# A change to a kernel

A Trainium2 kernel in raw Bass. Each change is traced through the code before it is run; then its result is given, and at the end why.

## The inputs

From the reference program:

~~~python
kernel_name = 'mk_adj_resnorm_d1_adj_r2_240e25'
_drawn_inputs = setup_inputs
def setup_inputs(seed: int=0):
    np.random.seed(seed)
    _w = jnp.asarray
    def _rec_inputs():
        import jax
        import jax.numpy as jnp
        _gk = jax.random.key(seed)
        x = -0.0002928 + 1 * jax.random.normal(jax.random.fold_in(_gk, 1), (3327, 512), jnp.float32)
        _w = (1.0 + jnp.arange(3327, dtype=jnp.float32)) ** (-0.5)
        _w = _w / _w.mean()
        _pij = jnp.clip(0.00120228 * _w[:, None] * _w[None, :], 0.0, 1.0)
        _a = jax.random.uniform(jax.random.fold_in(_gk, 2), (3327, 3327)) < _pij
        _af = _a.astype(jnp.float32)
        adj = _af
        return (x, adj)
    x, adj = _rec_inputs()
    def _L0_gnn_setup():
        import jax, jax.numpy as jnp
        import numpy as np
        import math
        SENT_DIM = 512
        N_SENT = 2048
        key = jax.random.key(seed)
        ks = jax.random.split(key, 8)
        D = SENT_DIM
        s = 1.0 / math.sqrt(D)
        return {'sent_embed': jax.random.normal(ks[0], (N_SENT, D), dtype=jnp.float32), 'adj_tensor': jax.random.randint(ks[1], (N_SENT, N_SENT), 0, 2).astype(jnp.float32), 'W_q': jax.random.uniform(ks[2], (D, D), jnp.float32, -s, s), 'b_q': jax.random.uniform(ks[3], (D,), jnp.float32, -s, s), 'W_k': jax.random.uniform(ks[4], (D, D), jnp.float32, -s, s), 'b_k': jax.random.uniform(ks[5], (D,), jnp.float32, -s, s), 'W_v': jax.random.uniform(ks[6], (D, D), jnp.float32, -s, s), 'b_v': jax.random.uniform(ks[7], (D,), jnp.float32, -s, s)}
    _L0_gnn_all = _L0_gnn_setup()
    _L0_gnn_in = {k: v for k, v in _L0_gnn_all.items() if k in ('W_q', 'b_q', 'W_k', 'b_k', 'W_v', 'b_v')}
    del _L0_gnn_all
    return {'x': x, 'adj': adj, 'L0_gnn_W_q': _L0_gnn_in['W_q'], 'L0_gnn_b_q': _L0_gnn_in['b_q'], 'L0_gnn_W_k': _L0_gnn_in['W_k'], 'L0_gnn_b_k': _L0_gnn_in['b_k'], 'L0_gnn_W_v': _L0_gnn_in['W_v'], 'L0_gnn_b_v': _L0_gnn_in['b_v']}
def setup_inputs(seed=0):
    import zlib
    import numpy as np
    out = dict(_drawn_inputs(seed))
    spreads = {}
    factors = {'L0_gnn_b_q': 28.826, 'L0_gnn_b_k': 64.0, 'L0_gnn_b_v': 3.276}
    for name, (base, spread) in spreads.items():
        noise = np.random.default_rng([zlib.crc32(name.encode()), seed]).standard_normal(out[name].shape)
        drawn = base * np.exp(spread * noise) if base else spread * noise
        out[name] = jnp.asarray(drawn.astype(out[name].dtype))
    for name, factor in factors.items():
        out[name] = (out[name] * factor).astype(out[name].dtype)
    return out
~~~

## The kernel

This version passes the check below.

~~~python
import math
import concourse.bass as bass
from concourse import mybir
from contextlib import ExitStack
P = 128
def graph_attention_kernel(nc, x, adj, w_q, b_q, w_k, b_k, w_v, b_v, out):
    f32, f16, u32 = mybir.dt.float32, mybir.dt.float16, mybir.dt.uint32
    ALU, ACT, AX = mybir.AluOpType, mybir.ActivationFunctionType, mybir.AxisListType
    N, D = x.shape
    KD = D // P
    TILES = -(-N // P)
    LAST_ROWS = N - (TILES - 1) * P
    PAIRS = TILES // 2
    NP = TILES * P
    BLK = 512
    BLOCKS = -(-N // BLK)
    width = [min(BLK, N - b * BLK) for b in range(BLOCKS)]
    chunks = [-(-w // P) for w in width]
    NB = BLOCKS * BLK
    STEPS = 2 * BLOCKS
    LAG_V = 2 * BLOCKS
    LAG_E, LAG_T = BLOCKS, BLOCKS + 1
    SOFTMAX = [tuple(range(b, min(b + 2, BLOCKS))) for b in range(0, BLOCKS, 2)]
    Q = 32
    QUADS = P // Q
    GROUPS = [(0, BLOCKS // 2 + 1), (BLOCKS // 2 + 1, BLOCKS)]
    MOVED = 16 * QUADS * QUADS
    LAG_N = LAG_V + BLOCKS
    G_STEP = BLOCKS + 1
    assert TILES % 2 == 0 and BLOCKS % 2 == 1 and D == BLK
    WV_SCALE, V_SCALE, A_SCALE, G_SCALE = 2.0 ** 8, 2.0 ** 4, 2.0 ** 10, 2.0 ** 4
    FILL = 10000.0
    KAPPA = 1.0 / (math.sqrt(D) * FILL * G_SCALE)
    P_SHIFT = 13 * math.log(2.0)
    EPS = 1e-5
    ctx = ExitStack()
    with ctx:
        def sbuf(name, shape, dt):
            return ctx.enter_context(nc.sbuf_tensor(name, shape, dt))
        def sem(name):
            return ctx.enter_context(nc.semaphore(name))
        xT = sbuf("xT", [P, KD, 2, NP], f16)
        V = sbuf("V", [P, TILES, 2, D], f16)
        A = sbuf("A", [P, KD, 2, D], f16)
        r_all = sbuf("r_all", [P, TILES], f32)
        bv_rows = sbuf("bv_rows", [P, D], f32)
        identity = sbuf("identity", [P, P], f32)
        g_bias = sbuf("g_bias", [P, KD], f32)
        minus_half = sbuf("minus_half", [P, 1], f32)
        adj_t = [sbuf(f"adj_t{i}", [P, N], f32) for i in range(2)]
        probs = [sbuf(f"probs{i}", [P, NB], f32) for i in range(2)]
        x_in = [sbuf(f"x_in{i}", [P, D], f32) for i in range(2)]
        y = [sbuf(f"y{i}", [P, D], f32) for i in range(2)]
        G = [sbuf(f"G{i}", [P, KD, 2, P], f16) for i in range(2)]
        exp_bias = [sbuf(f"exp_bias{i}", [P, 1], f32) for i in range(2)]
        sums = [sbuf(f"sums{i}", [P, BLOCKS], f32) for i in range(2)]
        pairs = [sbuf(f"pairs{i}", [P, BLK, 2], f16) for i in range(2)]
        pairs_last = sbuf("pairs_last", [P, BLK, 2], f16)
        pT = sbuf("pT", [P, NB, 2], f16)
        g_full = sbuf("g_full", [P, KD, P], f32)
        mins = sbuf("mins", [P, BLOCKS], f32)
        lowest = sbuf("lowest", [P, 1], f32)
        total = sbuf("total", [P, 1], f32)
        inverse = sbuf("inverse", [P, 1], f32)
        row_sum = sbuf("row_sum", [P, 1], f32)
        minus_mean = sbuf("minus_mean", [P, 1], f32)
        square_sum = sbuf("square_sum", [P, 1], f32)
        eps = sbuf("eps", [P, 1], f32)
        var_eps = sbuf("var_eps", [P, 1], f32)
        rstd = sbuf("rstd", [P, 1], f32)
        bq_cols = sbuf("bq_cols", [P, KD], f32)
        bk_cols = sbuf("bk_cols", [P, KD], f32)
        c_rows = sbuf("c_rows", [P, D], f32)
        c_bias = sbuf("c_bias", [P, 1], f32)
        r_part = [sbuf(f"r_part{i}", [P, 1], f32) for i in range(2)]
        wv_in = adj_t[0][:, 0:KD * D].rearrange("p (k n) -> p k n", k=KD)
        wk_in = adj_t[1][:, 0:KD * D].rearrange("p (k n) -> p k n", k=KD)
        wq_in = probs[0][:, 0:KD * D].rearrange("p (k n) -> p k n", k=KD)
        bk_rows = pairs[0][:, :, :].rearrange("p n h -> p (n h)").bitcast(f32).rearrange(
            "p (k n) -> p k n", k=KD)
        WvT = probs[1][:, 0:KD * D].bitcast(f16).rearrange("p (k h n) -> p k h n", k=KD, h=2)
        bank = [ctx.enter_context(nc.psum_tensor(f"bank{i}", [P, BLK], f32)) for i in range(8)]
        score_bank, t_bank, o_bank, g_bank = bank[0:2], bank[2:4], bank[4:6], bank[6:8]
        squares = t_bank[0]
        w_bank = score_bank + g_bank
        wq_loaded, wk_loaded, biases_loaded = (sem(n) for n in ("wq_loaded", "wk_loaded", "biases_loaded"))
        wv_loaded = [sem(f"wv_loaded{m}") for m in range(KD)]
        x_loaded = [sem(f"x_loaded{i}") for i in range(2)]
        adj_loaded = [sem(f"adj_loaded{i}") for i in range(2)]
        stored = [sem(f"stored{i}") for i in range(2)]
        identity_ready, bk_rows_ready, wv_transposed, wvT_high, wvT_low, c_product, c_ready = (sem(n) for n in (
            "identity_ready", "bk_rows_ready", "wv_transposed", "wvT_high", "wvT_low", "c_product", "c_ready"))
        x_transposed, xT_high, xT_low, r_dot, r_ready, v_product, v_high, v_low = (sem(n) for n in (
            "x_transposed", "xT_high", "xT_low", "r_dot", "r_ready", "v_product", "v_high", "v_low"))
        a_product, a_high, a_low, g_bias_product, g_bias_ready = (sem(n) for n in (
            "a_product", "a_high", "a_low", "g_bias_product", "g_bias_ready"))
        g_product, g_full_ready, g_high, g_low = (sem(n) for n in ("g_product", "g_full_ready", "g_high", "g_low"))
        adj_scaled, scores_ready, scores_taken, filled, block_min, tile_min, bias_ready = (sem(n) for n in (
            "adj_scaled", "scores_ready", "scores_taken", "filled", "block_min", "tile_min", "bias_ready"))
        probs_ready, pair_high, pair_low, pairs_turned = (sem(n) for n in (
            "probs_ready", "pair_high", "pair_low", "pairs_turned"))
        group_turned = [sem(f"group_turned{g}") for g in range(len(GROUPS))]
        pT_free = [sem(f"pT_free{g}") for g in range(len(GROUPS))]
        squares_moved = [sem(f"squares_moved{g}") for g in range(len(GROUPS))]
        sums_taken, total_ready, inverse_ready, out_taken, resid_added = (sem(n) for n in (
            "sums_taken", "total_ready", "inverse_ready", "out_taken", "resid_added"))
        mean_ready, squares_ready, var_ready, rstd_ready, y_ready = (sem(n) for n in (
            "mean_ready", "squares_ready", "var_ready", "rstd_ready", "y_ready"))
        A_ORDER = [*range(1, KD), 0]
        block = ctx.enter_context(nc.Block())
        def wait(engine, semaphore, value):
            if not isinstance(value, int) or value > 0:
                engine.wait_ge(semaphore, value)
        def tile_of(p, j, lag):
            back = j - lag
            q, rest = divmod(back, STEPS)
            odd, b = divmod(rest, BLOCKS)
            if isinstance(p, int) and p + q < 0:
                return None, odd, b
            return 2 * (p + q) + odd, odd, b
        def pairs_of(odd, b):
            return pairs_last if b == BLOCKS - 1 else pairs[(odd + b) % 2]
        def softmax_blocks(p, j, lag):
            t, odd, i = tile_of(p, j, lag)
            return t, odd, SOFTMAX[i] if exists(t) and i < len(SOFTMAX) else ()
        def exists(t):
            return t is not None and (not isinstance(t, int) or t < TILES)
        @block.sync
        def _(sp):
            def load_x(t, odd, rows, free_after):
                for semaphore, count in free_after:
                    wait(sp, semaphore, count)
                sp.dma_start(x_in[odd][0:rows, :], x[bass.ds(t * P, rows), :]).then_inc(x_loaded[odd], 16)
            def rows_of(t):
                return LAST_ROWS if isinstance(t, int) and t == TILES - 1 else P
            def load_chunk(c, odd):
                load_x(c, odd, rows_of(c), [(x_transposed, c - 1), (r_dot, c - 1)])
            def weights(w):
                return w.rearrange("(k p) n -> p k n", p=P)
            for m in range(KD):
                sp.dma_start(wv_in[:, m, :], w_v[m * P:(m + 1) * P, :]).then_inc(wv_loaded[m], 16)
            load_chunk(0, 0)
            sp.dma_start(bq_cols[:, :], b_q.rearrange("(k p) -> p k", p=P),
                         allow_slow_non_contiguous=True).then_inc(biases_loaded, 16)
            sp.dma_start(bk_cols[:, :], b_k.rearrange("(k p) -> p k", p=P),
                         allow_slow_non_contiguous=True).then_inc(biases_loaded, 16)
            sp.dma_start(wq_in, weights(w_q)).then_inc(wq_loaded, 16)
            load_chunk(1, 1)
            sp.dma_start(bv_rows[:, :], b_v.rearrange("(a n) -> a n", a=1).broadcast_to([P, D])
                         ).then_inc(biases_loaded, 16)
            load_chunk(2, 0)
            load_chunk(3, 1)
            sp.dma_start(wk_in, weights(w_k)).then_inc(wk_loaded, 16)
            with sp.Fori(2, PAIRS - 1) as p:
                load_chunk(2 * p, 0)
                load_chunk(2 * p + 1, 1)
            load_chunk(TILES - 2, 0)
            load_chunk(TILES - 1, 1)
            def load_adj(t, odd):
                rows = rows_of(t)
                wait(sp, scores_taken, BLOCKS * (t - 1))
                sp.dma_start(adj_t[odd][0:rows, 0:N], adj[bass.ds(t * P, rows), :]).then_inc(adj_loaded[odd], 16)
            def load_residual(t, odd):
                free = [(resid_added, t - 1)]
                if isinstance(t, int) and t < 2:
                    free = [(x_transposed, TILES), (r_dot, TILES)]
                load_x(t, odd, rows_of(t), free)
            def store(t, odd):
                rows = rows_of(t)
                wait(sp, y_ready, t + 1)
                sp.dma_start(out[bass.ds(t * P, rows), :], y[odd][0:rows, :]).then_inc(stored[odd], 16)
            def move_squares(t, odd, g):
                first, end = GROUPS[g]
                n = BLK // QUADS
                sp.wait_ge(group_turned[g], t + 1)
                sp.wait_ge(pT_free[g], t + 1)
                cols = slice(first * BLK, end * BLK)
                turned = probs[odd][:, cols].rearrange("p (b n) -> p b n", n=BLK)
                moved = pT[:, cols, :].rearrange("p n h -> p (n h)").bitcast(f32).rearrange("p (b n) -> p b n", n=BLK)
                for i in range(QUADS):
                    for j in range(QUADS):
                        sp.dma_start(moved[j * Q:(j + 1) * Q, :, i * n:(i + 1) * n],
                                     turned[i * Q:(i + 1) * Q, :, j * n:(j + 1) * n]).then_inc(squares_moved[g], 16)
            def sp_step(p, j):
                t, odd, b = tile_of(p, j, BLOCKS)
                if exists(t) and b == 0 and (not isinstance(t, int) or t + 2 < TILES):
                    load_adj(t + 2, odd)
                t, odd, blocks = softmax_blocks(p, j, LAG_T)
                for g, (_, end) in enumerate(GROUPS):
                    if end - 1 in blocks:
                        move_squares(t, odd, g)
                t, odd, b = tile_of(p, j, LAG_N)
                if exists(t) and b == 3:
                    store(t, odd)
                    if not isinstance(t, int) or t + 2 < TILES:
                        load_residual(t + 2, odd)
            sp.wait_ge(wv_transposed, KD)
            load_adj(0, 0)
            load_residual(0, 0)
            load_residual(1, 1)
            sp.wait_ge(a_product, KD)
            sp.wait_ge(g_bias_product, 1)
            load_adj(1, 1)
            for free in pT_free:
                sp.sem_inc(free, 1)
            for p in range(2):
                for j in range(STEPS):
                    sp_step(p, j)
            with sp.Fori(2, PAIRS - 1) as p:
                for j in range(STEPS):
                    sp_step(p, j)
            for p in range(PAIRS - 1, PAIRS + 2):
                for j in range(STEPS):
                    sp_step(p, j)
            for odd in range(2):
                sp.wait_ge(stored[odd], 16 * PAIRS)
        @block.gpsimd
        def _(pool):
            nc.gpsimd.memset(identity[:, :], 0.0).then_inc(identity_ready, 1)
            nc.gpsimd.memset(minus_half[:, :], -0.5).then_inc(identity_ready, 1)
            nc.gpsimd.memset(eps[:, :], EPS).then_inc(identity_ready, 1)
            pool.wait_ge(identity_ready, 3)
            nc.gpsimd.affine_select(out=identity[:, :], in_=identity[:, :], compare_op=ALU.not_equal, fill=1.0,
                                    base=0, pattern=[[-1, P]], channel_multiplier=1).then_inc(identity_ready, 1)
            with pool.Fori(0, TILES) as t:
                pool.wait_ge(var_ready, t + 1)
                nc.gpsimd.tensor_tensor(rstd[:, :], var_eps[:, :], minus_half[:, :], ALU.pow).then_inc(rstd_ready, 1)
        @block.scalar
        def _(act):
            def copy(dst, src, scale=1.0):
                return nc.scalar.activation(dst, src, ACT.Copy, scale=scale)
            for k in range(KD):
                act.wait_ge(wv_transposed, k + 1)
                copy(WvT[:, k, 0, :], w_bank[k][:, :], WV_SCALE).then_inc(wvT_high, 1)
            def take_transposed_x(c, odd):
                act.wait_ge(x_transposed, c + 1)
                copy(xT[:, :, 0, bass.ds(c * P, P)], t_bank[odd][:, :].rearrange("p (k n) -> p k n", k=KD)
                     ).then_inc(xT_high, 1)
            def finish_r(c, odd):
                act.wait_ge(r_dot, c + 1)
                nc.scalar.activation(r_all[:, bass.ds(c, 1)], r_part[odd][:, :], ACT.Identity,
                                     bias=c_bias[:, :]).then_inc(r_ready, 1)
            def take_v(c, odd):
                act.wait_ge(v_product, c + 1)
                copy(V[:, bass.ds(c, 1), 0, :].rearrange("p a n -> p (a n)"), o_bank[odd][:, :], V_SCALE / WV_SCALE
                     ).then_inc(v_high, 1)
            def prepare_pair(p):
                for odd in range(2):
                    c = 2 * p + odd
                    if not isinstance(p, int) or c + 1 < TILES:
                        take_transposed_x(c + 1, 1 - odd)
                        finish_r(c + 1, 1 - odd)
                    take_v(c, odd)
            for c in range(2):
                take_transposed_x(c, c)
            take_v(0, 0)
            act.wait_ge(c_product, 1)
            copy(c_rows[:, :], g_bank[0][:, :], G_SCALE).then_inc(c_ready, 1)
            copy(c_bias[:, :], g_bank[1][:, 0:1], G_SCALE).then_inc(c_ready, 1)
            act.wait_ge(c_ready, 2)
            for c in range(2):
                finish_r(c, c)
            take_transposed_x(2, 0)
            finish_r(2, 0)
            take_v(1, 1)
            with act.Fori(1, PAIRS - 1) as p:
                prepare_pair(p)
            act.wait_ge(g_bias_product, 1)
            copy(g_bias[:, :], w_bank[0][:, 0:KD], G_SCALE).then_inc(g_bias_ready, 1)
            for k in A_ORDER:
                act.wait_ge(a_product, A_ORDER.index(k) + 1)
                copy(A[:, k, 0, :], w_bank[k][:, :], A_SCALE).then_inc(a_high, 1)
            act.wait_ge(g_bias_ready, 1)
            def take_g(p, odd):
                t = 2 * p + odd
                act.wait_ge(g_product, p + 1)
                wait(act, g_low, t)
                if odd:
                    wait(act, scores_ready, STEPS * p)
                for k in range(KD):
                    col = (k % 2) * 2 * P + odd * P
                    nc.scalar.activation(g_full[:, k, :], g_bank[k // 2][:, col:col + P], ACT.Identity,
                                         bias=g_bias[:, k:k + 1], scale=G_SCALE / A_SCALE).then_inc(g_full_ready, 1)
                act.wait_ge(g_full_ready, KD * (t + 1))
                copy(G[odd][:, :, 0, :], g_full[:, :, :]).then_inc(g_high, 1)
            def scale_adj(t, odd, b):
                if b == 0:
                    act.wait_ge(adj_loaded[odd], 8 * (t - odd) + 16)
                cols = slice(b * BLK, b * BLK + width[b])
                copy(adj_t[odd][:, cols], adj_t[odd][:, cols], KAPPA).then_inc(adj_scaled, 1)
            def exponentials(t, odd, b):
                if b == 0:
                    act.wait_ge(bias_ready, t + 1)
                    wait(act, sums_taken, t - 1)
                cols = slice(b * BLK, b * BLK + width[b])
                nc.scalar.activation(probs[odd][:, cols], probs[odd][:, cols], ACT.Exp, bias=exp_bias[odd][:, :],
                                     scale=-FILL, accum_out=sums[odd][:, b:b + 1]).then_inc(probs_ready, 1)
            def high_halves(t, odd, b):
                u = BLOCKS * t + b
                act.wait_ge(probs_ready, u + 1)
                wait(act, pairs_turned, u - 1)
                copy(pairs_of(odd, b)[:, 0:width[b], 0], probs[odd][:, b * BLK:b * BLK + width[b]]
                     ).then_inc(pair_high, 1)
            def square(t, odd):
                act.wait_ge(mean_ready, t + 1)
                nc.scalar.activation(squares[:, :], y[odd][:, :], ACT.Square, bias=minus_mean[:, :],
                                     accum_out=square_sum[:, :]).then_inc(squares_ready, 1)
                act.wait_ge(squares_ready, t + 1)
                nc.scalar.activation(var_eps[:, :], square_sum[:, :], ACT.Identity, scale=1.0 / D, bias=eps[:, :]
                                     ).then_inc(var_ready, 1)
            take_transposed_x(TILES - 1, 1)
            finish_r(TILES - 1, 1)
            take_v(TILES - 2, 0)
            take_g(0, 0)
            take_g(0, 1)
            take_v(TILES - 1, 1)
            for b in range(BLOCKS):
                scale_adj(0, 0, b)
            def act_step(p, j):
                if j == 1 and not (isinstance(p, int) and (p == 0 or p >= PAIRS)):
                    take_g(p, 1)
                t, odd, blocks = softmax_blocks(p, j, LAG_E)
                for b in blocks:
                    exponentials(t, odd, b)
                for b in blocks:
                    high_halves(t, odd, b)
                t, odd, b = tile_of(p, j, -BLOCKS)
                if exists(t):
                    scale_adj(t, odd, b)
                t, odd, b = tile_of(p, j, LAG_N)
                if exists(t) and b == 1:
                    square(t, odd)
                if j == G_STEP + 1 and not (isinstance(p, int) and p + 1 >= PAIRS):
                    take_g(p + 1, 0)
            for p in range(2):
                for j in range(STEPS):
                    act_step(p, j)
            with act.Fori(2, PAIRS - 1) as p:
                for j in range(STEPS):
                    act_step(p, j)
            for p in range(PAIRS - 1, PAIRS + 2):
                for j in range(STEPS):
                    act_step(p, j)
        @block.vector
        def _(dve):
            nc.vector.memset(bk_rows[:, :, :], 1.0).then_inc(bk_rows_ready, 1)
            nc.vector.memset(pairs_last[:, width[-1]:, :], 0.0)
            dve.wait_ge(bk_rows_ready, 1)
            dve.wait_ge(biases_loaded, 48)
            for k in range(KD):
                nc.vector.tensor_scalar(bk_rows[:, k, :], bk_rows[:, k, :], bk_cols[:, k:k + 1], None, ALU.mult
                                        ).then_inc(bk_rows_ready, 1)
            for k in range(KD):
                dve.wait_ge(wvT_high, k + 1)
                nc.vector.scalar_tensor_tensor(out=WvT[:, k, 1, :], in0=w_bank[k][:, :], scalar=WV_SCALE,
                                               in1=WvT[:, k, 0, :], op0=ALU.mult, op1=ALU.subtract
                                               ).then_inc(wvT_low, 1)
            def take_transposed_x(c, odd):
                dve.wait_ge(xT_high, c + 1)
                nc.vector.tensor_tensor(xT[:, :, 1, bass.ds(c * P, P)],
                                        t_bank[odd][:, :].rearrange("p (k n) -> p k n", k=KD),
                                        xT[:, :, 0, bass.ds(c * P, P)], ALU.subtract).then_inc(xT_low, 1)
            def dot_r(c, odd):
                wait(dve, r_ready, c - 1)
                dve.wait_ge(x_loaded[odd], 8 * (c - odd) + 16)
                nc.vector.tensor_tensor_reduce(out=y[odd][:, :], in0=x_in[odd][:, :], in1=c_rows[:, :], scale=1.0,
                                               scalar=0.0, op0=ALU.mult, op1=ALU.add, accum_out=r_part[odd][:, :]
                                               ).then_inc(r_dot, 1)
            def take_v(c, odd):
                dve.wait_ge(v_high, c + 1)
                row = bass.ds(c, 1)
                nc.vector.scalar_tensor_tensor(out=V[:, row, 1, :].rearrange("p a n -> p (a n)"),
                                               in0=o_bank[odd][:, :], scalar=V_SCALE / WV_SCALE,
                                               in1=V[:, row, 0, :].rearrange("p a n -> p (a n)"),
                                               op0=ALU.mult, op1=ALU.subtract).then_inc(v_low, 1)
            def prepare_pair(p):
                for odd in range(2):
                    c = 2 * p + odd
                    if not isinstance(p, int) or c + 1 < TILES:
                        take_transposed_x(c + 1, 1 - odd)
                        dot_r(c + 1, 1 - odd)
                    take_v(c, odd)
            for c in range(2):
                take_transposed_x(c, c)
            take_v(0, 0)
            dve.wait_ge(c_ready, 2)
            for c in range(2):
                dot_r(c, c)
            take_transposed_x(2, 0)
            dot_r(2, 0)
            take_v(1, 1)
            with dve.Fori(1, PAIRS - 1) as p:
                prepare_pair(p)
            for k in A_ORDER:
                dve.wait_ge(a_high, A_ORDER.index(k) + 1)
                nc.vector.scalar_tensor_tensor(out=A[:, k, 1, :], in0=w_bank[k][:, :], scalar=A_SCALE,
                                               in1=A[:, k, 0, :], op0=ALU.mult, op1=ALU.subtract).then_inc(a_low, 1)
            def take_g(t, odd):
                dve.wait_ge(g_high, t + 1)
                nc.vector.tensor_tensor(G[odd][:, :, 1, :], g_full[:, :, :], G[odd][:, :, 0, :], ALU.subtract
                                        ).then_inc(g_low, 1)
            def fill_scores(t, odd, b):
                s = BLOCKS * t + b
                w = width[b]
                cols = slice(b * BLK, b * BLK + w)
                dve.wait_ge(scores_ready, s + 1)
                dve.wait_ge(adj_scaled, s + 1)
                for g, (first, _) in enumerate(GROUPS):
                    if b == first:
                        wait(dve, squares_moved[g], MOVED * (t - 1))
                u = probs[odd][:, cols]
                nc.vector.scalar_tensor_tensor(out=u, in0=score_bank[(odd + b) % 2][:, 0:w],
                                               scalar=r_all[:, bass.ds(t, 1)], in1=adj_t[odd][:, cols],
                                               op0=ALU.add, op1=ALU.mult).then_inc(scores_taken, 1)
                dve.wait_ge(scores_taken, s + 1)
                nc.vector.scalar_tensor_tensor(out=u, in0=u, scalar=0.0, in1=u, op0=ALU.is_equal,
                                               op1=ALU.subtract).then_inc(filled, 1)
            def minimum(t, odd, b):
                s = BLOCKS * t + b
                cols = slice(b * BLK, b * BLK + width[b])
                dve.wait_ge(filled, s + 1)
                nc.vector.tensor_reduce(mins[:, b:b + 1], probs[odd][:, cols], axis=AX.X, op=ALU.min
                                        ).then_inc(block_min, 1)
                if b == BLOCKS - 1:
                    dve.wait_ge(block_min, s + 1)
                    nc.vector.tensor_reduce(lowest[:, :], mins[:, :], axis=AX.X, op=ALU.min).then_inc(tile_min, 1)
                    dve.wait_ge(tile_min, t + 1)
                    nc.vector.tensor_scalar(exp_bias[odd][:, :], lowest[:, :], FILL, P_SHIFT, ALU.mult, ALU.add
                                            ).then_inc(bias_ready, 1)
            def low_halves(t, odd, b):
                dve.wait_ge(pair_high, BLOCKS * t + b + 1)
                own = pairs_of(odd, b)
                nc.vector.tensor_tensor(own[:, 0:width[b], 1], probs[odd][:, b * BLK:b * BLK + width[b]],
                                        own[:, 0:width[b], 0], ALU.subtract).then_inc(pair_low, 1)
            def turn_squares(t, odd, b):
                dve.wait_ge(pair_low, BLOCKS * t + b + 1)
                words = pairs_of(odd, b)[:, :, :].rearrange("p n h -> p (n h)").bitcast(u32)
                turned = probs[odd][:, b * BLK:(b + 1) * BLK].bitcast(u32)
                nc.vector.transpose(turned.rearrange("p (q n c) -> p c q n", q=QUADS, n=Q),
                                    words.rearrange("p (c q n) -> p c q n", q=QUADS, n=Q)).then_inc(pairs_turned, 1)
                for g, (_, end) in enumerate(GROUPS):
                    if b == end - 1:
                        dve.wait_ge(pairs_turned, BLOCKS * t + end)
                        dve.sem_inc(group_turned[g], 1)
            def finish_tile(t, odd):
                dve.wait_ge(probs_ready, BLOCKS * (t + 1))
                nc.vector.tensor_reduce(total[:, :], sums[odd][:, :], axis=AX.X, op=ALU.add).then_inc(sums_taken, 1)
                dve.wait_ge(sums_taken, t + 1)
                nc.vector.tensor_scalar(total[:, :], total[:, :], V_SCALE, None, ALU.mult).then_inc(total_ready, 1)
                dve.wait_ge(total_ready, t + 1)
                nc.vector.reciprocal(inverse[:, :], total[:, :]).then_inc(inverse_ready, 1)
                dve.wait_ge(inverse_ready, t + 1)
                dve.wait_ge(pT_free[-1], t + 2)
                wait(dve, stored[odd], 8 * (t - odd))
                nc.vector.scalar_tensor_tensor(out=y[odd][:, :], in0=o_bank[odd][:, :], scalar=inverse[:, :],
                                               in1=bv_rows[:, :], op0=ALU.mult, op1=ALU.add).then_inc(out_taken, 1)
                dve.wait_ge(out_taken, t + 1)
                dve.wait_ge(x_loaded[odd], 16 * PAIRS + 8 * (t - odd) + 16)
                nc.vector.scalar_tensor_tensor(out=y[odd][:, :], in0=y[odd][:, :], scalar=0.0, in1=x_in[odd][:, :],
                                               op0=ALU.max, op1=ALU.add, accum_out=row_sum[:, :]).then_inc(resid_added, 1)
                dve.wait_ge(resid_added, t + 1)
                nc.vector.tensor_scalar(minus_mean[:, :], row_sum[:, :], -1.0 / D, None, ALU.mult
                                        ).then_inc(mean_ready, 1)
            def normalise(t, odd):
                dve.wait_ge(rstd_ready, t + 1)
                nc.vector.tensor_scalar(y[odd][:, :], y[odd][:, :], minus_mean[:, :], rstd[:, :], ALU.add,
                                        ALU.mult).then_inc(y_ready, 1)
            take_transposed_x(TILES - 1, 1)
            dot_r(TILES - 1, 1)
            take_v(TILES - 2, 0)
            take_g(0, 0)
            take_g(1, 1)
            take_v(TILES - 1, 1)
            dve.wait_ge(r_ready, TILES)
            def dve_step(p, j):
                now, odd, b = tile_of(p, j, 0)
                if exists(now):
                    fill_scores(now, odd, b)
                before, odd_before, blocks = softmax_blocks(p, j, LAG_T)
                for b_before in blocks:
                    low_halves(before, odd_before, b_before)
                for b_before in blocks:
                    turn_squares(before, odd_before, b_before)
                if exists(now):
                    minimum(now, odd, b)
                if j == 1 and not (isinstance(p, int) and (p == 0 or p >= PAIRS)):
                    take_g(2 * p + 1, 1)
                if j == G_STEP + 1 and not (isinstance(p, int) and p + 1 >= PAIRS):
                    take_g(2 * p + 2, 0)
                t, odd, b = tile_of(p, j, LAG_N)
                if exists(t) and b == 0:
                    finish_tile(t, odd)
                if exists(t) and b == 2:
                    normalise(t, odd)
            for p in range(2):
                for j in range(STEPS):
                    dve_step(p, j)
            with dve.Fori(2, PAIRS - 1) as p:
                for j in range(STEPS):
                    dve_step(p, j)
            for p in range(PAIRS - 1, PAIRS + 2):
                for j in range(STEPS):
                    dve_step(p, j)
        @block.tensor
        def _(pe):
            def product(dst, lhs, rhs, n, j):
                nc.tensor.matmul(dst, lhs[0], rhs[0], start=(j == 0), stop=False)
                nc.tensor.matmul(dst, lhs[0], rhs[1], start=False, stop=False)
                return nc.tensor.matmul(dst, lhs[1], rhs[0], start=False, stop=(j == n - 1))
            pe.wait_ge(identity_ready, 4)
            for m in range(KD):
                pe.wait_ge(wv_loaded[m], 16)
                for k in range(KD):
                    last = nc.tensor.transpose(w_bank[k][:, m * P:(m + 1) * P], wv_in[:, m, k * P:(k + 1) * P],
                                               identity[:, :])
                    if m == KD - 1:
                        last.then_inc(wv_transposed, 1)
            def transpose_x(c, odd):
                pe.wait_ge(x_loaded[odd], 8 * (c - odd) + 16)
                wait(pe, xT_low, c - 1)
                for k in range(KD):
                    last = nc.tensor.transpose(t_bank[odd][:, k * P:(k + 1) * P], x_in[odd][:, k * P:(k + 1) * P],
                                               identity[:, :])
                last.then_inc(x_transposed, 1)
            def v_rows(c, odd):
                pe.wait_ge(xT_low, c + 1)
                if isinstance(c, int) and c == 0:
                    pe.wait_ge(wvT_low, KD)
                wait(pe, v_low, c - 1)
                nodes = bass.ds(c * P, P)
                for k in range(KD):
                    last = product(o_bank[odd][:, :], (xT[:, k, 0, nodes], xT[:, k, 1, nodes]),
                                   (WvT[:, k, 0, :], WvT[:, k, 1, :]), KD, k)
                last.then_inc(v_product, 1)
            def prepare_pair(p):
                for odd in range(2):
                    c = 2 * p + odd
                    if not isinstance(p, int) or c + 1 < TILES:
                        transpose_x(c + 1, 1 - odd)
                    v_rows(c, odd)
            for c in range(2):
                transpose_x(c, c)
            v_rows(0, 0)
            pe.wait_ge(wq_loaded, 16)
            pe.wait_ge(bk_rows_ready, 1 + KD)
            for k in range(KD):
                nc.tensor.matmul(g_bank[0][:, :], bk_rows[:, k, :], wq_in[:, k, :], start=(k == 0), stop=(k == KD - 1))
            for k in range(KD):
                last = nc.tensor.matmul(g_bank[1][:, 0:1], bk_rows[:, k, :], bq_cols[:, k:k + 1], start=(k == 0),
                                        stop=(k == KD - 1))
            last.then_inc(c_product, 1)
            transpose_x(2, 0)
            v_rows(1, 1)
            with pe.Fori(1, PAIRS - 1) as p:
                prepare_pair(p)
            pe.wait_ge(wk_loaded, 16)
            pe.wait_ge(c_ready, 2)
            for m in range(KD):
                for k in range(KD):
                    last = nc.tensor.matmul(w_bank[0][:, m:m + 1], wk_in[:, k, m * P:(m + 1) * P], bq_cols[:, k:k + 1],
                                            start=(k == 0), stop=(k == KD - 1))
            last.then_inc(g_bias_product, 1)
            for m in A_ORDER:
                if m == 0:
                    pe.wait_ge(g_bias_ready, 1)
                for k in range(KD):
                    last = nc.tensor.matmul(w_bank[m][:, :], wq_in[:, k, m * P:(m + 1) * P], wk_in[:, k, :],
                                            start=(k == 0), stop=(k == KD - 1))
                last.then_inc(a_product, 1)
            def g_columns(p):
                nodes = bass.ds(p * 2 * P, 2 * P)
                for m in range(KD):
                    cols = slice((m % 2) * 2 * P, (m % 2 + 1) * 2 * P)
                    for k in range(KD):
                        at = slice(m * P, (m + 1) * P)
                        last = product(g_bank[m // 2][:, cols], (A[:, k, 0, at], A[:, k, 1, at]),
                                       (xT[:, k, 0, nodes], xT[:, k, 1, nodes]), KD, k)
                last.then_inc(g_product, 1)
            def scores(t, odd, b):
                s = BLOCKS * t + b
                if b == 0:
                    pe.wait_ge(g_low, t + 1)
                wait(pe, scores_taken, s - 1)
                nodes = slice(b * BLK, b * BLK + width[b])
                for k in range(KD):
                    last = product(score_bank[(odd + b) % 2][:, 0:width[b]], (G[odd][:, k, 0, :], G[odd][:, k, 1, :]),
                                   (xT[:, k, 0, nodes], xT[:, k, 1, nodes]), KD, k)
                last.then_inc(scores_ready, 1)
            def times_v(t, odd, b):
                for g, (first, _) in enumerate(GROUPS):
                    if b == first:
                        pe.wait_ge(squares_moved[g], MOVED * (t + 1))
                if b == 0:
                    wait(pe, out_taken, t - 1)
                if b == 0 and isinstance(t, int) and t == 0:
                    pe.wait_ge(v_low, TILES)
                high, low = (pT[:, b * BLK:(b + 1) * BLK, h].rearrange("p (i c) -> p c i", i=P) for h in range(2))
                for i in range(chunks[b]):
                    c = b * (BLK // P) + i
                    last = product(o_bank[odd][:, :], (high[:, i, :], low[:, i, :]),
                                   (V[:, c, 0, :], V[:, c, 1, :]), TILES, c)
                for g, (_, end) in enumerate(GROUPS):
                    if b == end - 1:
                        last.then_inc(pT_free[g], 1)
            transpose_x(TILES - 1, 1)
            v_rows(TILES - 2, 0)
            pe.wait_ge(a_low, KD)
            g_columns(0)
            v_rows(TILES - 1, 1)
            def pe_step(p, j):
                t, odd, b = tile_of(p, j, 0)
                if exists(t):
                    scores(t, odd, b)
                if j == G_STEP and not (isinstance(p, int) and p + 1 >= PAIRS):
                    g_columns(p + 1)
                t, odd, b = tile_of(p, j, LAG_V)
                if exists(t):
                    times_v(t, odd, b)
            for p in range(2):
                for j in range(STEPS):
                    pe_step(p, j)
            with pe.Fori(2, PAIRS - 1) as p:
                for j in range(STEPS):
                    pe_step(p, j)
            for p in range(PAIRS - 1, PAIRS + 2):
                for j in range(STEPS):
                    pe_step(p, j)
_INS = ['x', 'adj', 'L0_gnn_W_q', 'L0_gnn_b_q', 'L0_gnn_W_k', 'L0_gnn_b_k', 'L0_gnn_W_v', 'L0_gnn_b_v']
_OUTS = [((3327, 512), 'float32')]
def kernel(**inputs):
    import numpy as _np
    import concourse.bacc as _bacc
    from concourse import mybir as _mybir
    from concourse.bass_utils import run_bass_kernel_spmd as _run
    nc = _bacc.Bacc("TRN2", target_bir_lowering=False, num_devices=1)
    arrays, args = {}, []
    for name in _INS:
        a = _np.ascontiguousarray(inputs[name])
        arrays[f"in_{name}_dram"] = a
        args.append(nc.dram_tensor(f"in_{name}_dram", a.shape, _mybir.dt.from_np(a.dtype), kind="ExternalInput").ap())
    for i, (shape, dtype) in enumerate(_OUTS):
        dt = _mybir.dt.from_np(_np.dtype(dtype))
        args.append(nc.dram_tensor(f"out_{i}_dram", shape, dt, kind="ExternalOutput").ap())
    graph_attention_kernel(nc, *args)
    r = _run(nc, [arrays], core_ids=[0])
    got = tuple(r.results[0][f"out_{i}_dram"] for i in range(len(_OUTS)))
    return got[0]
~~~

## The check

Each version is built for the chip and then run in the instruction-level simulator with its race detector on. The run must end, and the outputs must be finite and agree with the reference within bounds. A version can fail by a data race, a semaphore race, a deadlock, NaN or inf, wrong values, a read of memory that it has not written, or a refusal by the build. The simulator fills memory that was never written with NaN and refuses most reads of bytes that still belong to an earlier tile.

## Change 1, to the kernel above

~~~diff
--- before.py
+++ after.py
@@ -26,7 +26,7 @@
     GROUPS = [(0, BLOCKS // 2 + 1), (BLOCKS // 2 + 1, BLOCKS)]
     MOVED = 16 * QUADS * QUADS
     LAG_N = LAG_V + BLOCKS
-    G_STEP = BLOCKS + 1
+    G_STEP, G_EVEN_STEP, G_ODD_STEP = BLOCKS + 4, BLOCKS + 5, 5
     assert TILES % 2 == 0 and BLOCKS % 2 == 1 and D == BLK
     WV_SCALE, V_SCALE, A_SCALE, G_SCALE = 2.0 ** 8, 2.0 ** 4, 2.0 ** 10, 2.0 ** 4
     FILL = 10000.0
@@ -83,7 +83,8 @@
         score_bank, t_bank, o_bank, g_bank = bank[0:2], bank[2:4], bank[4:6], bank[6:8]
         squares = t_bank[0]
         w_bank = score_bank + g_bank
-        wq_loaded, wk_loaded, biases_loaded = (sem(n) for n in ("wq_loaded", "wk_loaded", "biases_loaded"))
+        wk_loaded, biases_loaded, bv_loaded = (sem(n) for n in ("wk_loaded", "biases_loaded", "bv_loaded"))
+        wq_loaded = [sem(f"wq_loaded{m}") for m in range(KD)]
         wv_loaded = [sem(f"wv_loaded{m}") for m in range(KD)]
         x_loaded = [sem(f"x_loaded{i}") for i in range(2)]
         adj_loaded = [sem(f"adj_loaded{i}") for i in range(2)]
@@ -137,17 +138,18 @@
                 load_x(c, odd, rows_of(c), [(x_transposed, c - 1), (r_dot, c - 1)])
             def weights(w):
                 return w.rearrange("(k p) n -> p k n", p=P)
+            sp.dma_start(bk_cols[:, :], b_k.rearrange("(k p) -> p k", p=P),
+                         allow_slow_non_contiguous=True).then_inc(biases_loaded, 16)
+            sp.dma_start(bq_cols[:, :], b_q.rearrange("(k p) -> p k", p=P),
+                         allow_slow_non_contiguous=True).then_inc(biases_loaded, 16)
+            load_chunk(0, 0)
+            load_chunk(1, 1)
+            for m in range(KD):
+                sp.dma_start(wq_in[:, m, :], w_q[m * P:(m + 1) * P, :]).then_inc(wq_loaded[m], 16)
             for m in range(KD):
                 sp.dma_start(wv_in[:, m, :], w_v[m * P:(m + 1) * P, :]).then_inc(wv_loaded[m], 16)
-            load_chunk(0, 0)
-            sp.dma_start(bq_cols[:, :], b_q.rearrange("(k p) -> p k", p=P),
-                         allow_slow_non_contiguous=True).then_inc(biases_loaded, 16)
-            sp.dma_start(bk_cols[:, :], b_k.rearrange("(k p) -> p k", p=P),
-                         allow_slow_non_contiguous=True).then_inc(biases_loaded, 16)
-            sp.dma_start(wq_in, weights(w_q)).then_inc(wq_loaded, 16)
-            load_chunk(1, 1)
             sp.dma_start(bv_rows[:, :], b_v.rearrange("(a n) -> a n", a=1).broadcast_to([P, D])
-                         ).then_inc(biases_loaded, 16)
+                         ).then_inc(bv_loaded, 16)
             load_chunk(2, 0)
             load_chunk(3, 1)
             sp.dma_start(wk_in, weights(w_k)).then_inc(wk_loaded, 16)
@@ -229,9 +231,6 @@
         def _(act):
             def copy(dst, src, scale=1.0):
                 return nc.scalar.activation(dst, src, ACT.Copy, scale=scale)
-            for k in range(KD):
-                act.wait_ge(wv_transposed, k + 1)
-                copy(WvT[:, k, 0, :], w_bank[k][:, :], WV_SCALE).then_inc(wvT_high, 1)
             def take_transposed_x(c, odd):
                 act.wait_ge(x_transposed, c + 1)
                 copy(xT[:, :, 0, bass.ds(c * P, P)], t_bank[odd][:, :].rearrange("p (k n) -> p k n", k=KD)
@@ -247,22 +246,22 @@
             def prepare_pair(p):
                 for odd in range(2):
                     c = 2 * p + odd
-                    if not isinstance(p, int) or c + 1 < TILES:
+                    if not isinstance(c, int) or c > 0:
                         take_transposed_x(c + 1, 1 - odd)
                         finish_r(c + 1, 1 - odd)
                     take_v(c, odd)
             for c in range(2):
                 take_transposed_x(c, c)
-            take_v(0, 0)
             act.wait_ge(c_product, 1)
-            copy(c_rows[:, :], g_bank[0][:, :], G_SCALE).then_inc(c_ready, 1)
-            copy(c_bias[:, :], g_bank[1][:, 0:1], G_SCALE).then_inc(c_ready, 1)
+            copy(c_rows[:, :], o_bank[0][:, :], G_SCALE).then_inc(c_ready, 1)
+            copy(c_bias[:, :], o_bank[1][:, 0:1], G_SCALE).then_inc(c_ready, 1)
             act.wait_ge(c_ready, 2)
             for c in range(2):
                 finish_r(c, c)
-            take_transposed_x(2, 0)
-            finish_r(2, 0)
-            take_v(1, 1)
+            for k in range(KD):
+                act.wait_ge(wv_transposed, k + 1)
+                copy(WvT[:, k, 0, :], w_bank[k][:, :], WV_SCALE).then_inc(wvT_high, 1)
+            prepare_pair(0)
             with act.Fori(1, PAIRS - 1) as p:
                 prepare_pair(p)
             act.wait_ge(g_bias_product, 1)
@@ -317,7 +316,7 @@
             for b in range(BLOCKS):
                 scale_adj(0, 0, b)
             def act_step(p, j):
-                if j == 1 and not (isinstance(p, int) and (p == 0 or p >= PAIRS)):
+                if j == G_ODD_STEP and not (isinstance(p, int) and (p == 0 or p >= PAIRS)):
                     take_g(p, 1)
                 t, odd, blocks = softmax_blocks(p, j, LAG_E)
                 for b in blocks:
@@ -330,7 +329,7 @@
                 t, odd, b = tile_of(p, j, LAG_N)
                 if exists(t) and b == 1:
                     square(t, odd)
-                if j == G_STEP + 1 and not (isinstance(p, int) and p + 1 >= PAIRS):
+                if j == G_EVEN_STEP and not (isinstance(p, int) and p + 1 >= PAIRS):
                     take_g(p + 1, 0)
             for p in range(2):
                 for j in range(STEPS):
@@ -346,15 +345,10 @@
             nc.vector.memset(bk_rows[:, :, :], 1.0).then_inc(bk_rows_ready, 1)
             nc.vector.memset(pairs_last[:, width[-1]:, :], 0.0)
             dve.wait_ge(bk_rows_ready, 1)
-            dve.wait_ge(biases_loaded, 48)
+            dve.wait_ge(biases_loaded, 32)
             for k in range(KD):
                 nc.vector.tensor_scalar(bk_rows[:, k, :], bk_rows[:, k, :], bk_cols[:, k:k + 1], None, ALU.mult
                                         ).then_inc(bk_rows_ready, 1)
-            for k in range(KD):
-                dve.wait_ge(wvT_high, k + 1)
-                nc.vector.scalar_tensor_tensor(out=WvT[:, k, 1, :], in0=w_bank[k][:, :], scalar=WV_SCALE,
-                                               in1=WvT[:, k, 0, :], op0=ALU.mult, op1=ALU.subtract
-                                               ).then_inc(wvT_low, 1)
             def take_transposed_x(c, odd):
                 dve.wait_ge(xT_high, c + 1)
                 nc.vector.tensor_tensor(xT[:, :, 1, bass.ds(c * P, P)],
@@ -376,19 +370,21 @@
             def prepare_pair(p):
                 for odd in range(2):
                     c = 2 * p + odd
-                    if not isinstance(p, int) or c + 1 < TILES:
+                    if not isinstance(c, int) or c > 0:
                         take_transposed_x(c + 1, 1 - odd)
                         dot_r(c + 1, 1 - odd)
                     take_v(c, odd)
             for c in range(2):
                 take_transposed_x(c, c)
-            take_v(0, 0)
             dve.wait_ge(c_ready, 2)
             for c in range(2):
                 dot_r(c, c)
-            take_transposed_x(2, 0)
-            dot_r(2, 0)
-            take_v(1, 1)
+            for k in range(KD):
+                dve.wait_ge(wvT_high, k + 1)
+                nc.vector.scalar_tensor_tensor(out=WvT[:, k, 1, :], in0=w_bank[k][:, :], scalar=WV_SCALE,
+                                               in1=WvT[:, k, 0, :], op0=ALU.mult, op1=ALU.subtract
+                                               ).then_inc(wvT_low, 1)
+            prepare_pair(0)
             with dve.Fori(1, PAIRS - 1) as p:
                 prepare_pair(p)
             for k in A_ORDER:
@@ -452,6 +448,8 @@
                 dve.wait_ge(inverse_ready, t + 1)
                 dve.wait_ge(pT_free[-1], t + 2)
                 wait(dve, stored[odd], 8 * (t - odd))
+                if isinstance(t, int) and t == 0:
+                    dve.wait_ge(bv_loaded, 16)
                 nc.vector.scalar_tensor_tensor(out=y[odd][:, :], in0=o_bank[odd][:, :], scalar=inverse[:, :],
                                                in1=bv_rows[:, :], op0=ALU.mult, op1=ALU.add).then_inc(out_taken, 1)
                 dve.wait_ge(out_taken, t + 1)
@@ -483,9 +481,9 @@
                     turn_squares(before, odd_before, b_before)
                 if exists(now):
                     minimum(now, odd, b)
-                if j == 1 and not (isinstance(p, int) and (p == 0 or p >= PAIRS)):
+                if j == G_ODD_STEP and not (isinstance(p, int) and (p == 0 or p >= PAIRS)):
                     take_g(2 * p + 1, 1)
-                if j == G_STEP + 1 and not (isinstance(p, int) and p + 1 >= PAIRS):
+                if j == G_EVEN_STEP and not (isinstance(p, int) and p + 1 >= PAIRS):
                     take_g(2 * p + 2, 0)
                 t, odd, b = tile_of(p, j, LAG_N)
                 if exists(t) and b == 0:
@@ -507,14 +505,6 @@
                 nc.tensor.matmul(dst, lhs[0], rhs[0], start=(j == 0), stop=False)
                 nc.tensor.matmul(dst, lhs[0], rhs[1], start=False, stop=False)
                 return nc.tensor.matmul(dst, lhs[1], rhs[0], start=False, stop=(j == n - 1))
-            pe.wait_ge(identity_ready, 4)
-            for m in range(KD):
-                pe.wait_ge(wv_loaded[m], 16)
-                for k in range(KD):
-                    last = nc.tensor.transpose(w_bank[k][:, m * P:(m + 1) * P], wv_in[:, m, k * P:(k + 1) * P],
-                                               identity[:, :])
-                    if m == KD - 1:
-                        last.then_inc(wv_transposed, 1)
             def transpose_x(c, odd):
                 pe.wait_ge(x_loaded[odd], 8 * (c - odd) + 16)
                 wait(pe, xT_low, c - 1)
@@ -526,6 +516,7 @@
                 pe.wait_ge(xT_low, c + 1)
                 if isinstance(c, int) and c == 0:
                     pe.wait_ge(wvT_low, KD)
+                    pe.wait_ge(c_ready, 2)
                 wait(pe, v_low, c - 1)
                 nodes = bass.ds(c * P, P)
                 for k in range(KD):
@@ -535,26 +526,31 @@
             def prepare_pair(p):
                 for odd in range(2):
                     c = 2 * p + odd
-                    if not isinstance(p, int) or c + 1 < TILES:
+                    if not isinstance(c, int) or c > 0:
                         transpose_x(c + 1, 1 - odd)
                     v_rows(c, odd)
+            pe.wait_ge(identity_ready, 4)
             for c in range(2):
                 transpose_x(c, c)
-            v_rows(0, 0)
-            pe.wait_ge(wq_loaded, 16)
             pe.wait_ge(bk_rows_ready, 1 + KD)
             for k in range(KD):
-                nc.tensor.matmul(g_bank[0][:, :], bk_rows[:, k, :], wq_in[:, k, :], start=(k == 0), stop=(k == KD - 1))
+                pe.wait_ge(wq_loaded[k], 16)
+                nc.tensor.matmul(o_bank[0][:, :], bk_rows[:, k, :], wq_in[:, k, :], start=(k == 0), stop=(k == KD - 1))
             for k in range(KD):
-                last = nc.tensor.matmul(g_bank[1][:, 0:1], bk_rows[:, k, :], bq_cols[:, k:k + 1], start=(k == 0),
+                last = nc.tensor.matmul(o_bank[1][:, 0:1], bk_rows[:, k, :], bq_cols[:, k:k + 1], start=(k == 0),
                                         stop=(k == KD - 1))
             last.then_inc(c_product, 1)
-            transpose_x(2, 0)
-            v_rows(1, 1)
+            for m in range(KD):
+                pe.wait_ge(wv_loaded[m], 16)
+                for k in range(KD):
+                    last = nc.tensor.transpose(w_bank[k][:, m * P:(m + 1) * P], wv_in[:, m, k * P:(k + 1) * P],
+                                               identity[:, :])
+                    if m == KD - 1:
+                        last.then_inc(wv_transposed, 1)
+            prepare_pair(0)
             with pe.Fori(1, PAIRS - 1) as p:
                 prepare_pair(p)
             pe.wait_ge(wk_loaded, 16)
-            pe.wait_ge(c_ready, 2)
             for m in range(KD):
                 for k in range(KD):
                     last = nc.tensor.matmul(w_bank[0][:, m:m + 1], wk_in[:, k, m * P:(m + 1) * P], bq_cols[:, k:k + 1],
~~~

### Trace

1. The diff, in its order.
- `G_STEP` goes from 8 to 11 (BLOCKS = 7), and `G_EVEN_STEP` = 12 and `G_ODD_STEP` = 5 are new.
- Semaphores: `wq_loaded` becomes four, and `bv_loaded` is new.
- SP: the order becomes bk, bq, x chunks 0 and 1, w_q in four DMAs, w_v, b_v, then chunks 2, 3 and w_k.
- ACT: the `WvT` high copies move behind `finish_r`; the c product is read from `o_bank`; `prepare_pair(0)` replaces the unrolled lines under a new condition; `take_g` moves to steps 5 and 12.
- DVE: `biases_loaded` is awaited at 32; the `WvT` low halves move; `bv_loaded` is awaited in `finish_tile`; `take_g` moves.
- PE: the w_v transposes move after the c product; the c product goes to `o_bank`; `v_rows` for chunk 0 also waits for `c_ready`; the later `c_ready` wait is gone.

2. Constants: TILES = 26, PAIRS = 13, KD = 4, STEPS = 14, LAG_E = 7, LAG_T = 8, LAG_V = 14, LAG_N = 21. The semaphore lists add up to 68, under the 256 on the core, of which some are reserved.

3. Bias loads. `biases_loaded` now has two DMAs, bk and bq, and 32 is their full sum. Per the Trainium skill's DMA page only the full count means that all data landed, and 32 needs both in full. PE reads `bq_cols` with no wait of its own, but it first executes `pe.wait_ge(bk_rows_ready, 1 + KD)`. DVE makes the last four of those increments after `dve.wait_ge(biases_loaded, 32)`, so bq is covered.

4. `bv_rows`. Its only reader is `finish_tile`. The new wait needs an integer t equal to 0. At p = 1, j = 7, back = -14, q = -1, rest = 0, so t = 0 in a Python-unrolled pass, and the wait is emitted. Tile 1 comes at p = 2, j = 0 inside the loop, later on the same DVE queue. The wait comes before the first read.

5. w_q. Each DMA fills `wq_in[:, m, :]` and raises its own `wq_loaded[m]`. PE waits for `wq_loaded[k]` before using slice k. The A products read all slices later on PE, after all four waits. The storage is `probs[0]`, first overwritten by `fill_scores(0, 0, 0)` after `scores_ready` 1, which PE raises after the A products.

6. SP stalls. `load_chunk(2, 0)` waits for `x_transposed` 1 and `r_dot` 1. Does `r_dot` need something SP has yet to issue? `dot_r(0)` needs `c_ready` 2, hence `c_product`, hence w_q, bk, bq and chunks 0 and 1 (through ACT's first takes). All are issued earlier. The w_v and b_v DMAs also precede that wait.

7. Start order on the engines.
- PE: transposes of chunks 0 and 1, c product, w_v transposes, then `v_rows(0, 0)`, which waits for `xT_low` 1, `wvT_low` 4 and `c_ready` 2.
- ACT: takes chunks 0 and 1, waits for `c_product`, copies twice, `finish_r` 0 and 1, then the `WvT` copies.
- DVE: bk rows, takes 0 and 1, waits for `c_ready`, `dot_r` 0 and 1, then the `WvT` lows.
`finish_r(1)` needs `r_dot` 2, which needs no `WvT`. The chain ends at w_v loads with no waits in front, so no circle exists here. `identity_ready` 4 still precedes the first transpose.

8. `prepare_pair(0)`. For c = 0 the guard `not isinstance(c, int) or c > 0` is false, so only v for chunk 0 is done. For c = 1 chunk 2 is transposed and then v for chunk 1 is made. That is the former order on PE, ACT and DVE alike. In the loop c is symbolic and the guard is true. At p = 11 chunks 23 and 24 are transposed; chunk 25 remains after the loop. `transpose_x(2, 0)` waits for `x_loaded[0]` 32 and `xT_low` 1, so both `x_in[0]` and `t_bank[0]` are ready.

9. `o_bank` now holds c. Can `v_rows` overwrite it before ACT has read it? ACT reads `o_bank[0]` and `o_bank[1][:, 0:1]`, each copy raising `c_ready`. `v_rows(0, 0)` has `pe.wait_ge(c_ready, 2)`, and `v_rows(1, 1)` follows on PE. Both banks are protected. `c_product` sits on the last matmul, and matmuls complete in program order per the Trainium skill's TensorE page, so bank 0 is finished too. Each product's first matmul has `start`, which resets accumulation.

10. `w_bank` reuse. The w_v transposes are the first users of the score and g banks. Bank k is complete at m = 3, where `wv_transposed` rises to k + 1; ACT reads it then, and DVE after `wvT_high` k + 1. The later writers, `g_bias_product` into `w_bank[0]` and the A products, follow `wvT_low` 4 on PE. The deleted `c_ready` wait guarded c in `g_bank`, where c no longer lives. `c_bias` and `c_rows` have their readers behind `c_ready` 2.

11. `g_columns(p + 1)` at j = 11 has no wait of its own. Might it overwrite `g_bank` while ACT still reads the odd half for tile 2p + 1? At j = 7 PE ran `scores(2p + 1, 1, 0)` after `g_low` 2p + 2. DVE raises that after `g_high`, after ACT finished all four reads. So j = 11 follows the reads, including for p = 0, where the odd half is taken before the loops.

12. G buffers. The odd `take_g` at j = 5 waits for `scores_ready` 14p, which covers tile 2p - 1, the last reader of `G[1]`. The even one at j = 12 waits for `g_product` p + 2, behind scores at j = 11, so tile 2p's reads of `G[0]` (j = 0 to 6) are over. `g_full` is guarded by `wait(act, g_low, t)`: t = 2p + 1 is reached by DVE's step 12 of the previous pair, and t = 2p + 2 by its step 5.

13. Does moving the takes close a circle?
- ACT step 5 needs PE through step 13 of pair p - 1, and DVE step 12 there.
- DVE step 5 first runs `fill_scores(2p, 5)` and `minimum`, needing PE step 5 and an `adj_scaled` made a tile earlier.
- PE first needs the odd `g_low` at step 7.
- PE step 11 needs `scores_taken` through DVE step 9; ACT step 12 needs PE step 11; DVE step 12 needs ACT step 12; PE needs the even `g_low` at step 0 of pair p + 1.
All edges run forward.

14. SP's slow waits. `move_squares(2p - 1, 1, 1)` at SP step 4 waits for `pT_free[1]` 2p, raised by `times_v(2p - 2, 6)` at PE step 6, before PE's step 7. The move of tile 2p, group 1, at SP step 11 waits for PE step 13. PE step 13 needs `scores_taken` through DVE step 11, ahead of DVE's take at 12. The adjacency that ACT scales at step 12 was requested at SP step 7. These close as well.

15. Ends. At p = 12 the odd take runs at j = 5 and the even take is skipped, matching `g_columns` skipped at p + 1 = 13. At p = 13 and 14 both are skipped. Increments and waits on `g_low`, `g_high` and `g_product` agree: 26, 26, 13.

16. Weighing. No arithmetic changes, so values should agree as before, and no operand has a new type or an illegal engine. The riskiest access is c in `o_bank`, closed by `pe.wait_ge(c_ready, 2)` in `v_rows`; next is `g_columns` at step 11, closed by `pe.wait_ge(g_low, t + 1)` at step 7. No fault is found, and the forecast is a pass.

Verdict before the run: it passes the check (chance of passing: 94 in 100).

### Result

The version passed the check.

## Why change 1 passed

A near version failed with a data race:

~~~text
PsumBankConflict: PSUM bank conflict (core 0): Activation READ(bank6) and the earlier PE WRITE(bank6) both use PSUM bank 6, partitions 0-31, and nothing orders them: the earlier instruction is PE instruction #31 and engine Activation is only synchronized with PE instructions through #16.
Prior Instruction I-2268 :  PE Matmult out=[dt.float32@bank6_set+384:[[512, 128], [1, 128]]] in=[dt.float32@identity_set:[[128, 128], [1, 128]], dt.float32@adj_t0_set+1792:[[3327, 128], [1, 128]]] start_tensor_calc=True stop_tensor_calc=True is_transpose=True tile_size=(128, 128) tile_position=(0, 0)  update:S[wv_transposed]++1
[cut]
~~~

From that version to this one:

~~~diff
--- before.py
+++ after.py
@@ -254,6 +254,6 @@
                 take_transposed_x(c, c)
             act.wait_ge(c_product, 1)
-            copy(c_rows[:, :], g_bank[0][:, :], G_SCALE).then_inc(c_ready, 1)
-            copy(c_bias[:, :], g_bank[1][:, 0:1], G_SCALE).then_inc(c_ready, 1)
+            copy(c_rows[:, :], o_bank[0][:, :], G_SCALE).then_inc(c_ready, 1)
+            copy(c_bias[:, :], o_bank[1][:, 0:1], G_SCALE).then_inc(c_ready, 1)
             act.wait_ge(c_ready, 2)
             for c in range(2):
@@ -517,4 +517,5 @@
                 if isinstance(c, int) and c == 0:
                     pe.wait_ge(wvT_low, KD)
+                    pe.wait_ge(c_ready, 2)
                 wait(pe, v_low, c - 1)
                 nodes = bass.ds(c * P, P)
@@ -535,7 +536,7 @@
             for k in range(KD):
                 pe.wait_ge(wq_loaded[k], 16)
-                nc.tensor.matmul(g_bank[0][:, :], bk_rows[:, k, :], wq_in[:, k, :], start=(k == 0), stop=(k == KD - 1))
+                nc.tensor.matmul(o_bank[0][:, :], bk_rows[:, k, :], wq_in[:, k, :], start=(k == 0), stop=(k == KD - 1))
             for k in range(KD):
-                last = nc.tensor.matmul(g_bank[1][:, 0:1], bk_rows[:, k, :], bq_cols[:, k:k + 1], start=(k == 0),
+                last = nc.tensor.matmul(o_bank[1][:, 0:1], bk_rows[:, k, :], bq_cols[:, k:k + 1], start=(k == 0),
                                         stop=(k == KD - 1))
             last.then_inc(c_product, 1)
@@ -551,5 +552,4 @@
                 prepare_pair(p)
             pe.wait_ge(wk_loaded, 16)
-            pe.wait_ge(c_ready, 2)
             for m in range(KD):
                 for k in range(KD):
~~~

The easiest place to break was the move of the w_v transposes to after the c product. `w_bank = score_bank + g_bank` includes banks 6 and 7, and PE goes straight from c to those transposes. In the near version c lived in `g_bank`.

Its message shows the hazard. PE's first 16 instructions are 8 x transposes and 4 + 4 c matmuls, so #16 raises `c_product`, the last PE point Activation knew. #31 is the fifteenth w_v transpose, m = 3, k = 2, writing bank 6 at column 384. The Activation read is therefore very likely `copy(c_rows[:, :], g_bank[0][:, :], G_SCALE)`. Nothing made PE wait for that copy: `pe.wait_ge(c_ready, 2)` came only after the `prepare_pair` loop.

Here c sits in `o_bank`, banks 4 and 5, which the transposes do not touch. Their next writer is `v_rows(0, 0)`, now held by `pe.wait_ge(c_ready, 2)`, and `v_rows(1, 1)` follows it on PE. In the kernel before the change, c could use `g_bank` because `v_rows(0, 0)` with `pe.wait_ge(wvT_low, KD)` came between the w_v transposes and c.

The rule is the message's: two engines on one PSUM bank and quadrant must be ordered. The Trainium skill's PSUM page states the same of the chip.

The trace in hindsight. The forecast was right. Step 9 decided it: it found the new tenant of `o_bank` and closed it by `pe.wait_ge(c_ready, 2)`. Step 10 supplied the other half, that the w_v transposes are first in the score and g banks and that c no longer lives there.

Recounted: 68 semaphores, `tile_of` giving t = 0 at p = 1, j = 7, the `scores_taken` edges of step 13, and the step 14 moves at SP steps 4 and 11. The pass agrees with steps 11 to 14 on the moved `take_g` and `g_columns`; no near run tests those alone. No step rested on left-out lines.

To carry over. When a setup phase is moved so that a PSUM result and a later writer become neighbours on PE, list the banks behind each alias and check that the next writer of the result's bank waits for the copy that reads it, since a wait further down the queue comes too late.
